# A change to a kernel

A Trainium2 kernel in raw Bass. Each change is traced through the code before it is run; then its result is given, and at the end why.

## The inputs

From the reference program:

~~~python
kernel_name = 'mk_xattn_ffn_d2_seqx_r4_6f47c1'
~~~

The reference program's inputs, by name, type and shape:

~~~text
x: float32 [16, 256, 512]
ctx_2048: float32 [16, 256, 512]
L0_xattn_Wi: float32 [1536, 16]
L0_xattn_bi: float32 [16]
L0_xattn_Wf: float32 [1536, 16]
L0_xattn_bf: float32 [16]
L0_xattn_ln_scale: float32 [512]
L0_ffn_gate_weight: float32 [32, 512]
L0_ffn_gate_up_proj: float32 [32, 384, 512]
L0_ffn_down_proj: float32 [32, 512, 192]
L0_ffn_merge_groups: int32 [32]
L0_ffn_dominant_experts: int32 [8]
L1_xattn_ssm_kernel: float32 [32, 512]
L1_xattn_D: float32 [32]
L1_ffn_gate_w: float32 [512, 7]
L1_ffn_expert_bias: float32 [7]
L1_ffn_shared_w1: float32 [1, 512, 512]
L1_ffn_shared_w2: float32 [1, 256, 512]
L1_ffn_routed_w1: float32 [7, 512, 512]
L1_ffn_routed_w2: float32 [7, 256, 512]
~~~

## The kernel

This version passes the check below. Parts that the changes do not touch are left out, as marked.

~~~python
import itertools
from contextlib import ExitStack
import concourse.bass as bass
from concourse import mybir
F32 = mybir.dt.float32
BF16 = mybir.dt.bfloat16
I32 = mybir.dt.int32
U32 = mybir.dt.uint32
F32R = mybir.dt.float32r
ALU = mybir.AluOpType
ACT = mybir.ActivationFunctionType
AX = mybir.AxisListType.X
P = 128
BANK = 512
class Queue:
    def __init__(self, engine, step):
        self.run, self.step, self.steps, self.passed = engine, step, 0, {}
    def wait_ge(self, sem, value):
        if value > self.passed.get(id(sem), 0):
            self.run.wait_ge(sem, value)
            self.passed[id(sem)] = value
    def settle(self, ins):
        ins.then_inc(self.step, 1)
        self.steps += 1
        self.wait_ge(self.step, self.steps)
class Banks:
    def __init__(self, filled, emptied):
        self.filled, self.emptied = filled, emptied
# ... lines 29 to 32 left out
    def at(self, *key):
        bank, n = self.place[key]
        return bank, self.filled[bank], self.emptied[bank], n
# ... lines 36 to 48 left out
def build_program(nc, io, shapes):
    B, S, D = shapes["x"]
    T = B * S
    KT = D // P
    NH = shapes["bi"][0]
    DH = D // NH
    NE, NG = shapes["gate_weight"][0], shapes["dominant"][0]
# ... lines 56 to 62 left out
    ST = S // P
# ... lines 64 to 70 left out
    PAIRS = NH // 2
# ... lines 72 to 74 left out
    with main:
        named = {}
        def signal(name):
            if name not in named:
                named[name] = main.enter_context(nc.semaphore(name))
            return named[name]
# ... lines 81 to 84 left out
        sp = Queue(nc.sync, signal("sp_step"))
        psum = main.enter_context(nc.psum_tensor("psum", [P, 8 * BANK], F32))
        bank_t = [psum[:, i * BANK:(i + 1) * BANK] for i in range(8)]
        banks = Banks([signal(f"bank{i}_filled") for i in range(8)], [signal(f"bank{i}_emptied") for i in range(8)])
# ... lines 89 to 94 left out
        def sbuf(ctx, name, shape, dt=F32):
            return ctx.enter_context(nc.sbuf_tensor(name, shape, dt))
        ident = sbuf(main, "ident", [P, P])
# ... lines 98 to 103 left out
        ident_made = signal("ident_made")
        dve.run.memset(minus_half[:, :], -0.5)
        dve.run.memset(ident[:, :], 0.0).then_inc(ident_zeroed, 1)
        pool.wait_ge(ident_zeroed, 1)
        pool.run.affine_select(out=ident[:, :], in_=ident[:, :], compare_op=ALU.not_equal,
                               fill=1.0, base=0, pattern=[[-1, P]], channel_multiplier=1).then_inc(ident_made, 1)
        pool.wait_ge(ident_made, 1)
        pe.wait_ge(ident_made, 1)
        ln_variance = signal("ln_variance")
        ln_inverse = signal("ln_inverse")
        norms = itertools.count(1)
        def norm_statistics(src, n, at=0):
# ... lines 116 to 122 left out
        def norm_inverse(n, nth, at=0):
# ... lines 124 to 130 left out
        with both:
# ... lines 132 to 218 left out
            def gate_up_high(b, half, jl):
# ... lines 220 to 224 left out
                act.run.copy(a_t[0][:, jl, :], th[jl % 2][:, :]).then_inc(act_high, 1)
            def gate_up_dve(b, half, jl):
# ... lines 227 to 232 left out
                dve.run.tensor_tensor(tj, tj, t5, ALU.mult).then_inc(emptied, 1)
                dve.wait_ge(emptied, n + 1)
            def share_dve(b, half, jl):
# ... lines 236 to 238 left out
                dve.run.scalar_tensor_tensor(tj, tj, 0.5, bank_t[bank][:, 0:S], ALU.mult, ALU.mult).then_inc(emptied, 1)
            def gate_low_dve(b, half, jl):
# ... lines 241 to 245 left out
                dve.run.tensor_tensor(a_t[1][:, jl, :], tj, a_t[0][:, jl, :].bitcast(F32), ALU.subtract).then_inc(act_low, 1)
            def down_pe(b, half, i):
# ... lines 248 to 250 left out
                for jl in range(JH):
                    pe.wait_ge(act_low, (half * B + b) * JH + jl + 1)
# ... lines 253 to 259 left out
            one = ExitStack()
            with one:
# ... lines 262 to 267 stand in the diff
                ln_s = sb1("ln_s", [P, D])
# ... lines 269 to 275 stand in the diff
                pick = sb1("pick", [P, 2, NI], BF16)
                zero = sb1("zero_f", [NH, S])
                XB = ST * D
                RAW = KT * 2 * FI
                x_all = sb1("x_all", [P, 3 * XB + RAW])
                x_t = [x_all[:, i * XB:(i + 1) * XB].rearrange("p (t d) -> p t d", t=ST) for i in range(4)]
                stages = [x_all[:, 3 * XB:3 * XB + RAW]]
                CB, VB, EB = KT * S, ST * NH * VW, 2 * 3 * P
                spare = sb1("operands", [P, 4 * CB + 2 * VB + 3 * EB + XB])
                c_t = [spare[:, i * CB:(i + 1) * CB].rearrange("p (k n) -> p k n", k=KT) for i in range(2)]
                q_t = [spare[:, (2 + i) * CB:(3 + i) * CB].rearrange("p (k n) -> p k n", k=KT) for i in range(2)]
                v_tok = [spare[:, 4 * CB + i * VB:4 * CB + (i + 1) * VB].rearrange("p (t h c) -> p t h c", t=ST, h=NH)
# ... lines 288 to 293 left out
                fg = sb1("fg", [NH, S])
                ig = sb1("ig", [NH, S])
                la = sb1("la", [NH, S])
                gm = sb1("gm", [GW, S])
                nm = sb1("nm", [NH, S])
                parts = sb1("parts", [GW, 3, S], BF16)
                mg = [sb1(f"mg{i}", [P, 2, S], BF16) for i in range(2)]
                h_t = sb1("h_t", [P, ST, NH, VW])
                us = sb1("us", [P, ST, NH, DH])
# ... lines 303 to 308 stand in the diff
                top = sb1("top", [P, ST, 8])
                nmx = sb1("nmx", [P, ST])
                ex = sb1("ex", [P, ST, NE])
                rep = sb1("rep", [P, ST, NE])
                ssum = sb1("ssum", [P, ST])
                ex3 = sb1("ex3", [P, ST, 3, NE], BF16)
                hs = hsq[:, :, :, :].rearrange("p t h c -> p (t h c)")
                n_if = 3 * KT * 2 * NH
                wif_raw = hs[:, 0:n_if].rearrange("p (c k n) -> p c k n", c=3, k=KT)
                wr_raw = hs[:, n_if:n_if + KT * NE].rearrange("p (k n) -> p k n", k=KT)
# ... lines 319 to 321 left out
                xp = [us[:, :, :, :].rearrange("p t h c -> p t (h c)"), hsq[:, :, :, :].rearrange("p t h c -> p t (h c)"), x_t[2]]
                xn3 = spare[:, 0:XB].rearrange("p (t d) -> p t d", t=ST)
                xn3_t = [spare[:, (1 + i) * XB:(2 + i) * XB].rearrange("p (k n) -> p k n", k=KT) for i in range(2)]
                stage2_loaded = [signal(f"stage2_loaded{i}") for i in range(len(stages2))]
# ... lines 326 to 331 stand in the diff
                    if b < 2:
                        sp.wait_ge(x_moved[b], 32 * len(range(b, B, 4)))
# ... lines 334 to 338 left out
                def fetch_partial(b):
                    sp.wait_ge(x_moved[b % 4], 32 * (b // 4 + 1))
                    if b < 2:
                        sp.wait_ge(xn_ready, B)
                    elif b == 2:
                        sp.wait_ge(x_moved[2], 32 * len(range(2, B, 4)))
# ... lines 345 to 349 left out
                c_loaded = signal("c_loaded")
# ... lines 351 to 357 left out
                setup_zeroed = signal("setup_zeroed")
                patterns_made = signal("patterns_made")
# ... lines 360 to 365 stand in the diff
                xn_ready = signal("xn_ready")
                xn3_ready = signal("xn3_ready")
# ... lines 368 to 372 left out
                decay_exp = signal("decay_exp")
                masked = signal("masked")
# ... lines 375 to 380 stand in the diff
                h_inverse = signal("h_inverse")
                xt_high = signal("xt_high")
# ... lines 383 to 406 stand in the diff
                    yield [("weighted", a, 7)]
                order = operands(0)
                for b in range(B + 2):
                    if b == B:
                        order.append(("fetch_weights", b))
                    for n, slot in enumerate(slots(b)):
                        for stage in slot:
                            if b == B + 1 and stage[0] == "down" and stage[2] == 0:
                                order += [("weights2", i) for i in range(GH)]
                            if 0 <= stage[1] < B:
                                order.append(stage)
                        if b < 2 and n % 2 and 3 * b + n // 2 < GH + JH // PER and n < 6:
                            order.append(("weights", 3 * b + n // 2))
# ... lines 420 to 426 stand in the diff
                    elif name == "weighted":
                        banks.plan((name, *at, b), 4)
                    elif name in ("router", "logits", "turn_shares"):
                        banks.plan((name, b), 7)
                    elif name == "gate_up":
                        banks.plan((name, b, 0, at[0]), 5 + (at[0] % 2 if b >= B - 2 else at[0] == 1))
# ... lines 433 to 438 left out
                def pair_filled(engine, n):
                    if n >= 0:
                        bank, filled, emptied, m = banks.at("weighted", n % PAIRS, n // PAIRS)
                        engine.wait_ge(filled, m + 1)
                def head_rows(h):
                    return slice(h % 4 * DH, (h % 4 + 1) * DH)
                def tensor_attention():
                    pe.wait_ge(setup_made, 1)
# ... lines 447 to 450 left out
                    def all_emptied(stage, b):
                        for t in range(ST):
                            bank, filled, emptied, n = banks.at(stage, b, t)
                            pe.wait_ge(emptied, n + 1)
# ... lines 455 to 466 left out
                    def decays(b, p, piece):
# ... lines 468 to 479 left out
                    for name, b, *at in order:
                        if name == "turn_query":
# ... lines 482 to 485 left out
                            pe.wait_ge(xq_ready, b + 1)
                            for k in range(KT):
# ... lines 488 to 510 stand in the diff
                            pe.wait_ge(emptied, n)
                            pe.wait_ge(norm_log, b + 1)
                            for t in range(ST):
                                ins = pe.run.transpose(bank_t[bank][:, t * NH:(t + 1) * NH], nm[:, t * P:(t + 1) * P],
                                                       ident[0:NH, 0:NH])
# ... lines 516 to 525 left out
                        elif name == "step":
# ... lines 527 to 534 left out
                            for piece in range(2):
                                if s > 0:
                                    scores(b, s - 1, piece)
                                if s < PAIRS:
                                    decays(b, s, piece)
                        elif name == "weighted":
# ... lines 541 to 547 stand in the diff
                            for j in range(2):
                                for st, blk, tt in ((0, 0, 0), (1, 2, 0), (1, 1, 1)):
                                    ins = pe.run.matmul(hv[:, st, j, :], c[:, j, blk * P:(blk + 1) * P],
                                                        v_tok[b % 2][:, tt, 2 * p + j, :], start=(blk != 1), stop=(blk != 2))
                            ins.then_inc(filled, 1)
                        elif name == "turn_x":
# ... lines 554 to 593 left out
                def scalar_attention():
                    act.wait_ge(router_loaded, 64)
                    act.run.copy(w_router[0][:, :, :], wr_raw[:, :, :]).then_inc(router_high, 1)
                    pieces = dict(weight_pieces(0, stages))
                    pieces2 = dict(weight_pieces(1, stages2))
                    for name, b, *at in order:
                        if name == "weights2":
# ... lines 601 to 604 left out
                            for src, parts_ in pieces2[b]:
                                act.run.copy(parts_[0], src).then_inc(weight_high, 1)
                        elif name == "weights":
                            act.wait_ge(stage_loaded[0], loaded_by(b, 1))
                            for src, parts_ in pieces[b]:
                                act.run.copy(parts_[0], src).then_inc(weight_high, 1)
                        elif name == "turn_query":
                            t = at[0]
                            bank, filled, emptied, n = banks.at(name, b, t)
# ... lines 614 to 626 stand in the diff
                            act.run.activation(la[:, :], la[:, :], ACT.Ln, bias=1.0).then_inc(decay_log, 1)
                        elif name == "norms":
# ... lines 629 to 633 left out
                        elif name == "rows":
                            bank, filled, emptied, n = banks.at(name, b)
                            act.wait_ge(filled, n + 1)
                            act.wait_ge(decay_made, 2 * PAIRS * (b - 1))
                            act.run.copy(mg[b % 2][:, :, :], bank_t[bank].rearrange("p (a n) -> p a n", a=2)).then_inc(emptied, 1)
# ... lines 639 to 644 left out
                        elif name == "weighted":
# ... lines 646 to 651 left out
                            act.run.copy(h_t[:, :, 2 * p:2 * p + 2, :],
                                         bank_t[bank][:, 0:ST * 2 * VW].rearrange("p (t h c) -> p t h c", t=ST, h=2)
                                         ).then_inc(emptied, 1)
                        elif name == "sums":
# ... lines 656 to 661 stand in the diff
                            bank, filled, emptied, n = banks.at(name, b, i)
                            act.wait_ge(filled, n + 1)
                            act.run.copy(xn_t1[0][:, :, i * P:(i + 1) * P],
                                         bank_t[bank].rearrange("p (k n) -> p k n", k=KT)).then_inc(xt_high, 1)
                        elif name == "router":
                            bank, filled, emptied, n = banks.at(name, b)
                            act.wait_ge(filled, n + 1)
                            act.run.copy(lgt_s[:, :], bank_t[bank][0:NE, 0:S]).then_inc(emptied, 1)
# ... lines 670 to 678 left out
                        elif name == "gate_up":
                            gate_up_act(b, 0, at[0])
                        elif name == "gate_low":
                            gate_up_high(b, 0, at[0])
                def vector_attention():
                    def per_head(a):
                        return a[:, :, :].unsqueeze(3).broadcast_to([P, ST, NH, DH])
# ... lines 686 to 702 stand in the diff
                        for c in range(3):
                            dve.run.tensor_copy(
                                row_of[:, a, c, :].rearrange("p (r n) -> p r n", n=DH)[:, :, c * NI:(c + 1) * NI],
                                ident_b[0:GW, lo:lo + NH].rearrange("p (i r) -> p r i", r=4))
                    dve.settle(dve.run.tensor_reduce(head_sum[:, :], ident_b[0:NH, 0:NH].rearrange("p (i r) -> p i r", r=4),
                                                     AX, ALU.add))
                    dve.run.tensor_copy(head_in[:, :], head_sum[:, :])
                    dve.wait_ge(gate_w_loaded, 64)
                    for lo in (0, NH):
                        at_ = 32 if lo else 0
                        dve.run.tensor_copy(w_if[:, 0, :, at_:at_ + NH], wif_raw[:, 0, :, lo:lo + NH])
                        ins = dve.run.tensor_tensor(w_if[:, 1, :, at_:at_ + NH], wif_raw[:, 1, :, lo:lo + NH],
                                                    wif_raw[:, 2, :, lo:lo + NH], ALU.add)
                    ins.then_inc(setup_made, 1)
                    dve.wait_ge(router_loaded, 64)
                    dve.settle(dve.run.tensor_copy(merge_f[:, :], merge_i[:, :]))
# ... lines 719 to 725 stand in the diff
                    dve.wait_ge(ssm_loaded, 32)
                    dve.settle(dve.run.memset(pad, 0.0))
# ... lines 728 to 730 left out
                    for name, b, *at in order:
                        x = x_t[b % 4]
                        if name == "weights2":
                            dve.wait_ge(stage2_loaded[b], loaded_by(b, len(stages2)))
                            for m, (src, parts_) in enumerate(pieces2[b]):
                                dve.wait_ge(weight_high, SPLITS + splits_before(b) + m + 1)
                                dve.run.tensor_tensor(parts_[1], src, parts_[0].bitcast(F32), ALU.subtract).then_inc(weight_low, 1)
                        elif name == "weights":
                            dve.wait_ge(stage_loaded[0], loaded_by(b, 1))
                            for m, (src, parts_) in enumerate(pieces[b]):
                                dve.wait_ge(weight_high, splits_before(b) + m + 1)
                                dve.run.tensor_tensor(parts_[1], src, parts_[0].bitcast(F32), ALU.subtract).then_inc(weight_low, 1)
# ... lines 743 to 745 left out
                        elif name == "apply_x":
                            dve.wait_ge(ln_inverse, norm_no["normalise_x", b])
                            if b:
                                bank, filled, emptied, n = banks.at("turn_query", b - 1, ST - 1)
                                dve.wait_ge(filled, n + 1)
                            for i in range(ST):
                                ins = dve.run.tensor_scalar(xq[:, i, :], x[:, i, :], mv[:, i, 0:1], rstd[:, i:i + 1],
                                                            ALU.subtract, ALU.mult)
                            ins.then_inc(xq_ready, 1)
                        elif name == "gates":
                            bank, filled, emptied, n = banks.at(name, b)
# ... lines 757 to 766 stand in the diff
                                for key in (("norms", b - 1), ("rows", b - 1)):
                                    bank, filled, emptied, n = banks.at(*key)
                                    dve.wait_ge(filled, n + 1)
                            dve.settle(dve.run.scalar_tensor_tensor(la[:, :], fg[:, :], 0.0, la[:, :], ALU.min, ALU.subtract))
                            dve.settle(dve.run.tensor_tensor_scan(fg[:, :], la[:, :], zero[:, :], 0.0, ALU.add, ALU.add))
                            dve.settle(dve.run.tensor_tensor(gm[0:NH, :], ig[:, :], fg[:, :], ALU.subtract))
                            dve.settle(dve.run.tensor_tensor_scan(gm[32:32 + NH, :], gm[0:NH, :], gm[0:NH, :], -3.0e38,
                                                                  ALU.max, ALU.max))
                            dve.run.scalar_tensor_tensor(nm[:, :], fg[:, :], -1.0, gm[32:32 + NH, :], ALU.mult,
                                                         ALU.subtract).then_inc(norm_log, 1)
# ... lines 777 to 785 left out
                        elif name == "step" and at[0] > 0:
# ... lines 787 to 790 left out
                            dve.run.scalar_tensor_tensor(c, psum[:, 2 * BANK:4 * BANK].rearrange("p (j c) -> p j c", j=2)[
                                :, :, 0:3 * P], float(DH) ** -0.5, c, ALU.mult, ALU.mult).then_inc(scored, 1)
# ... lines 793 to 803 left out
                        elif name == "spread":
                            dve.wait_ge(h_squared, b + 1)
                            dve.settle(dve.run.tensor_reduce(va[:, :, :], hsq[:, :, :, :], AX, ALU.add))
                            dve.run.scalar_tensor_tensor(va[:, :, :], va[:, :, :], 1.0 / DH, den[:, :, :], ALU.mult,
                                                         ALU.add).then_inc(h_summed, 1)
# ... lines 809 to 826 left out
                        elif name == "turn_x":
# ... lines 828 to 831 left out
                            dve.run.tensor_tensor(xn_t1[1][:, :, i * P:(i + 1) * P],
                                                  bank_t[bank].rearrange("p (k n) -> p k n", k=KT),
                                                  xn_t1[0][:, :, i * P:(i + 1) * P].bitcast(F32), ALU.subtract).then_inc(emptied, 1)
                        elif name == "logits":
# ... lines 836 to 839 left out
                            dve.run.tensor_tensor(lg[:, :, :], tv, nmx[:, :].unsqueeze(2).broadcast_to([P, ST, NE]),
                                                  ALU.subtract).then_inc(emptied, 1)
# ... lines 842 to 873 left out
                def gpsimd_attention():
# ... lines 875 to 879 left out
                    for name, b, *at in order:
                        if name == "normalise_x":
# ... lines 882 to 887 stand in the diff
                            diag = e_t[n % 3][:, :, 0:2 * P]
                            pool.run.affine_select(out=diag, in_=diag, compare_op=ALU.is_ge, fill=0.0, base=0,
                                                   pattern=[[0, 2], [0, 2], [1, P]], channel_multiplier=-1).then_inc(masked, 1)
                        elif name == "sums":
# ... lines 892 to 897 stand in the diff
                        elif name == "spread":
                            pool.wait_ge(h_summed, b + 1)
# ... lines 900 to 902 left out
                def sync_attention():
                    def load_batch(b):
# ... lines 905 to 909 left out
                        if b >= 2:
                            sp.wait_ge(score_made, 2 * PAIRS * (b - 1))
                        sp.run.dma_start(c_t[b % 2][:, :, :], ctr[:, :, b * S:(b + 1) * S]).then_inc(c_loaded, 16)
                    sp.run.dma_start(wif_raw[:, :, :, :], io["w_if"].rearrange("(c k p) n -> p c k n", p=P, c=3)
                                     ).then_inc(gate_w_loaded, 16)
                    sp.run.dma_start(b_if[0:NH, :], io["bi"].rearrange("(n a) -> n a", a=1)).then_inc(gate_w_loaded, 16)
                    sp.run.dma_start(b_if[32:32 + NH, :], io["bf"].rearrange("(n a) -> n a", a=1)).then_inc(gate_w_loaded, 16)
# ... lines 917 to 919 left out
                    for name, b, *at in order:
                        if name == "load":
                            load_batch(b)
                            if b == 0:
                                sp.run.dma_start(dom[:, :], io["dominant"].rearrange("(a n) -> a n", a=1)).then_inc(dom_loaded, 16)
                                sp.run.dma_start(wr_raw[:, :, :], io["gate_weight_t"].rearrange("(k p) n -> p k n", p=P)
                                                 ).then_inc(router_loaded, 16)
                                for c in range(3):
                                    sp.run.dma_start(merge_i[c * NE:(c + 1) * NE, :], io["merge"].rearrange("(n a) -> n a", a=1)
                                                     ).then_inc(router_loaded, 16)
                                sp.run.dma_start(lag0, io["ssm"][:, 0:8]).then_inc(ssm_loaded, 16)
                                sp.run.dma_start(dskip, io["skip"].rearrange("(n a) -> n a", a=1)).then_inc(ssm_loaded, 16)
# ... lines 932 to 937 stand in the diff
                        elif name == "fetch_weights":
                            bank, filled, emptied, n = banks.at("weighted", PAIRS - 1, B - 1)
# ... lines 940 to 989 left out
                def tensor_second():
                    pe.wait_ge(decay_exp, B * PAIRS)
                    pe.wait_ge(scored, B * PAIRS)
# ... lines 993 to 1042 left out
                def vector_second():
                    for name, b, *at in order2:
                        if name == "turn":
                            for i in range(ST):
# ... lines 1047 to 1049 left out
                                dve.run.tensor_tensor(xn_t2[b % 2][1][:, :, i * P:(i + 1) * P],
                                                      bank_t[bank].rearrange("p (k n) -> p k n", k=KT),
                                                      xn_t2[b % 2][0][:, :, i * P:(i + 1) * P].bitcast(F32),
                                                      ALU.subtract).then_inc(emptied, 1)
# ... lines 1054 to 1079 left out
                def sync_second():
# ... lines 1081 to 1095 left out
                    for i in range(4):
                        sp.wait_ge(x_moved[i], 32 * len(range(i, B, 4)))
                    for i in range(3):
                        sp.wait_ge(xp_moved[i], 32 * len(range(i, B, 3)))
                    for i in range(2):
                        sp.wait_ge(q3_stored[i], 16 * len(range(i, B, 2)))
# ... lines 1102 to 1126 left out
        with cc:
# ... lines 1128 to 1234 left out
            def scalar_convolution():
                def prepare(g):
# ... lines 1237 to 1247 left out
                    act.run.copy(qx[g % 2][:, :, :, HR:15], q[:, :, :, 0:HR - 1]).then_inc(windowed, 1)
                def copy_unit(n):
# ... lines 1250 to 1253 left out
                    act.run.copy(yx[n % 2][:, :, 0:12], y[:, :, 20:4 * HR]).then_inc(copied, 1)
                def normalise(r):
# ... lines 1256 to 1277 left out
            def vector_convolution():
                dve.run.memset(fill[:, :], 0.0).then_inc(fill_zeroed, 1)
                def near_terms(n):
# ... lines 1281 to 1290 left out
                    dve.run.tensor_tensor(window(f, 4, [[HR * HR, KB], [4 * HR, 2], [HR, 4]]),
                                          far.unsqueeze(2).broadcast_to([P, KB, 2, 4]),
                                          window(q, 4, [[16, KB], [4, 2], [1, 4]]), ALU.mult).then_inc(near_done, 1)
                def sum_terms(n):
# ... lines 1295 to 1298 left out
                    dve.run.tensor_reduce(q, terms[n % 2][:, :, :, :], AX, ALU.add).then_inc(summed, 1)
# ... lines 1300 to 1318 left out
                for turn in turns:
# ... lines 1320 to 1328 left out
                    elif kind == "logits":
                        dve.wait_ge(logits_made, n + 1)
                        dve.wait_ge(gate_loaded, 32)
                        dve.run.tensor_tensor(aff[:, n * BLK:(n + 1) * BLK, :],
                                              bank_t[set_of[turn] * KT][:, 0:BLK * ER].rearrange("p (t n) -> p t n", n=ER),
                                              eb[:, :].unsqueeze(1).broadcast_to([P, BLK, ER]), ALU.add).then_inc(logits_read, 1)
# ... lines 1335 to 1338 left out
            def gpsimd_convolution():
                def pair_products(g):
# ... lines 1341 to 1346 left out
                    pool.run.tensor_tensor(out[:, :, 4 * HR:NP_], k[:, :, 0:4], k[:, :, 4:8], ALU.mult).then_inc(multiplied, 1)
                def crossed_terms(n):
# ... lines 1349 to 1352 left out
                    pool.run.tensor_tensor(window(terms[n % 2][:, :, :, :], 5, [[HR * HR, KB], [HR, HR], [1, 3]]),
                                           window(yx[n % 2][:, :, :], 3, [[44, KB], [4, HR], [3, 3]]),
                                           window(qx[g % 2][:, n % 2, :, :], 5, [[16, KB], [1, HR], [1, 3]]),
                                           ALU.mult).then_inc(crossed, 1)
                def inverse(r):
# ... lines 1358 to 1360 left out
                    pool.run.tensor_tensor(less_mean[r % 2][:, :], less_mean[r % 2][:, :], row_rstd[r % 2][:, :], ALU.mult).then_inc(row_norm_inverse, 1)
# ... lines 1362 to 1372 left out
            def sync_convolution():
# ... lines 1374 to 1412 left out
                for n in range(N):
                    if n == 4:
                        fetch_queries(1)
                        sp.run.dma_start(gw[:, :, :], io["gate_w"].rearrange("(k p) n -> p k n", p=P)).then_inc(gate_loaded, 16)
                        sp.run.dma_start(eb[:, :], io["expert_bias"].rearrange("(a n) -> a n", a=1).broadcast_to([P, ER])
                                         ).then_inc(gate_loaded, 16)
                    if n == 8:
                        sp.wait_ge(fill_zeroed, 1)
                        sp.run.dma_start(rows_d[T:T + P, :], fill[:, :]).then_inc(fill_stored, 16)
                        sp.run.dma_start(io["out"][T:T + P, :], fill[:, 0:D]).then_inc(fill_stored, 16)
# ... lines 1423 to 1451 left out
        with dd:
# ... lines 1453 to 1747 left out
            def scalar_late():
# ... lines 1749 to 1752 left out
                def high(call, f, c0, w, read_by):
# ... lines 1754 to 1758 left out
                    act.run.copy(hidden_t[0][:, f, c0:c0 + w], pr[:, 0:w]).then_inc(hidden_high, 1)
                for name, *at in order:
                    if name == "turn":
                        bank, filled, emptied, n = banks.at(name, *at)
                        act.wait_ge(filled, n + 1)
                        act.run.copy(rows[:, at[0], :], bank_t[bank]).then_inc(emptied, 1)
                    elif name == "weights":
                        n, i = at
                        src, parts = piece_of(n, i)
# ... lines 1768 to 1774 left out
                        act.run.copy(parts[0], src).then_inc(expert_high, 1)
# ... lines 1776 to 1781 left out
                    elif name == "split":
# ... lines 1783 to 1790 left out
                        act.run.copy(xts[blk % 2][0][:, :, j * P:(j + 1) * P], turned(i)).then_inc(split_high, 1)
# ... lines 1792 to 1816 left out
            def vector_late():
# ... lines 1818 to 1829 left out
                def product_dve(call, f, w):
# ... lines 1831 to 1835 left out
                    dve.run.tensor_tensor(pr[:, 0:w], sg[f][:, 0:w], bank_t[bank][:, 0:w], ALU.mult).then_inc(emptied, 1)
                def low_dve(call, f, c0, w):
# ... lines 1838 to 1840 left out
                    dve.run.tensor_tensor(hidden_t[1][:, f, c0:c0 + w], pr[:, 0:w], hidden_t[0][:, f, c0:c0 + w].bitcast(F32),
                                          ALU.subtract).then_inc(hidden_low, 1)
                def decide(i):
                    bank, filled, emptied, n = banks.at("total", i)
                    dve.wait_ge(filled, n + 1)
                    dve.run.tensor_scalar(refused[:, :], bank_t[bank][0:Q, 0:1], float(CAP) - 0.5, float(1 << BITS[i]),
                                          ALU.is_lt, ALU.mult).then_inc(emptied, 1)
# ... lines 1848 to 1851 left out
                for name, *at in order:
                    if name == "weights":
                        n, i = at
                        src, parts = piece_of(n, i)
                        dve.wait_ge(expert_loaded, 32 * (n + 1))
                        dve.wait_ge(expert_high, n * PIECES + i + 1)
                        dve.run.tensor_tensor(parts[1], src, parts[0].bitcast(F32), ALU.subtract).then_inc(expert_low, 1)
# ... lines 1859 to 1945 left out
                    elif name == "hot":
# ... lines 1947 to 1956 left out
                        dve.run.tensor_tensor(hot_lo[c % 2][:, :, :], slot_b[:, 0, n].unsqueeze(2).broadcast_to(shape),
                                              col_lo[:, :].unsqueeze(1).broadcast_to(shape), ALU.is_equal).then_inc(hot_made, 1)
# ... lines 1959 to 1987 left out
                    elif name == "slot_turn":
# ... lines 1989 to 1993 left out
                        dve.run.tensor_tensor(xts[e % 2][1][:, :, i * P:i * P + n],
                                              bank_t[bank].rearrange("p (k n) -> p k n", k=KT)[:, :, 0:n],
                                              xts[e % 2][0][:, :, i * P:i * P + n].bitcast(F32), ALU.subtract).then_inc(emptied, 1)
# ... lines 1997 to 2000 left out
                    elif name == "routed":
# ... lines 2002 to 2008 left out
                        dve.run.tensor_scalar(yg[i][0:n, :], bank_t[bank][0:n, :], xg[e % SETS * NT + i][0:n, D + e:D + e + 1], None,
                                              ALU.mult).then_inc(emptied, 1)
# ... lines 2011 to 2102 left out
def kernel(**inputs):
# ... lines 2104 to 2107 left out
    B, S, D = a["x"].shape
    T = B * S
    NH = a["L0_xattn_bi"].shape[0]
    ctx = a["ctx_2048"].reshape(T, D)
    ctx_t = np.ascontiguousarray(ctx.T)
    CH = a["L1_xattn_ssm_kernel"].shape[0]
# ... lines 2114 to 2120 stand in the diff
        "gate_weight_t": np.ascontiguousarray(a["L0_ffn_gate_weight"].T),
        "gate_up_t": np.ascontiguousarray(a["L0_ffn_gate_up_proj"].transpose(0, 2, 1)),
        "down_t": np.ascontiguousarray(a["L0_ffn_down_proj"].transpose(0, 2, 1)),
# ... lines 2124 to 2131 left out
    io = {k: nc.dram_tensor("in_" + k, list(v.shape), mybir.dt.from_np(v.dtype), kind="ExternalInput").ap()
          for k, v in arrays.items()}
    io["out"] = nc.dram_tensor("out_x", [T + 128, D], F32, kind="ExternalOutput").ap()
# ... lines 2135 to 2140 left out
~~~

## The check

Each version is built for the chip and then run in the instruction-level simulator with its race detector on. The run must end, and the outputs must be finite and agree with the reference within bounds. A version can fail by a data race, a semaphore race, a deadlock, NaN or inf, wrong values, a read of memory that it has not written, or a refusal by the build. The simulator fills memory that was never written with NaN and refuses most reads of bytes that still belong to an earlier tile. The race detector takes semaphore waits and drains, with what follows from them, as order. Queue order serves between TensorE's matmuls and transposes, except in the row-tile case below; on another engine it does not order a compute instruction's write after an earlier compute instruction's read, whatever the distance. It also counts as data races, when nothing orders them, two engines on one PSUM bank and 32-partition quadrant, reads included; two matmuls from different row tiles of one tiling mode into one bank and quadrant; and two Pool instructions in which different Q7 cores both read or both write the same 16 partitions, the cores being counted from each operand's start partition. A wait on an engine's compute instruction covers its earlier compute instructions. Most reads of SBUF or PSUM bytes last written under another tensor's name are refused, padding included.

## Change 1, to the kernel above

~~~diff
--- before.py
+++ after.py
@@ -262,6 +262,7 @@
                 def sb1(name, shape, dt=F32):
                     return sbuf(one, name, shape, dt)
                 GW = 32 + NH
+                GROUP = 64
                 NI = NH // 4
                 w_if = sb1("w_if", [P, 2, KT, GW])
                 b_if = sb1("b_if", [GW, 1])
@@ -269,7 +270,6 @@
                 w_router = [sb1(f"w_router_{c}", [P, KT, NE], F32R) for c in "hl"]
                 merge_i = sb1("merge_i", [3 * NE, 1], I32)
                 merge_f = sb1("merge_f", [3 * NE, 1])
-                centring = sb1("centring", [P, P])
                 row_of = sb1("row_of", [GW, 2, 3, P], BF16)
                 head_sum = sb1("head_sum", [NH, NI])
                 head_in = sb1("head_in", [NH, NI], BF16)
@@ -303,6 +303,7 @@
                 hsq = sb1("hsq", [P, ST, NH, DH])
                 den = sb1("den", [P, ST, NH])
                 va = sb1("va", [P, ST, NH])
+                vm = sb1("vm", [P, ST, NH])
                 en_tok = [sb1(f"en_tok{i}", [P, ST, NH]) for i in range(2)]
                 lgt_s = sb1("lgt_s", [NE, S])
                 lg = sb1("lg", [P, ST, NE])
@@ -326,6 +327,9 @@
                 xl_loaded = [signal(f"xl_loaded{i}") for i in range(2)]
                 xp_moved = [signal(f"xp{i}_loaded_then_stored") for i in range(3)]
                 xr = io["x"].rearrange("(b t p) d -> b p t d", p=P, t=ST)
+                vr = io["ctx"].rearrange("(b t p) (h c) -> b p t h c", p=P, t=ST, h=NH)
+                def raw_values(b):
+                    return hsq if b else us
                 ctr = io["ctx_t"].rearrange("(k p) n -> p k n", p=P)
                 def fetch_normalised(b):
                     sp.wait_ge(xn2_stored, 16 * (b + 1))
@@ -360,6 +364,7 @@
                 group_ready = signal("group_ready")
                 router_high = signal("router_high")
                 setup_made = signal("setup_made")
+                router_split = signal("router_split")
                 pick_summed = signal("pick_summed")
                 pick_ready = signal("pick_ready")
                 xq_ready = signal("xq_ready")
@@ -375,6 +380,9 @@
                 score_made = signal("score_made")
                 scored = signal("scored")
                 den_ready = signal("den_ready")
+                values_loaded = signal("values_loaded")
+                values_summed = signal("values_summed")
+                values_ready = signal("values_ready")
                 h_squared = signal("h_squared")
                 h_scaled = signal("h_scaled")
                 h_summed = signal("h_summed")
@@ -383,24 +391,24 @@
                 logits_exp = signal("logits_exp")
                 shares_ready = signal("shares_ready")
                 def operands(b):
-                    return [("load", b), ("normalise_x", b), ("apply_x", b), ("turn_query", b, 0), ("turn_query", b, 1),
-                            ("values", b, 0), ("gates", b), ("values", b, 1), ("decays", b), ("parts", b), ("norms", b),
+                    return [("load", b), ("load_values", b), ("normalise_x", b), ("apply_x", b), ("turn_query", b, 0),
+                            ("turn_query", b, 1), ("gates", b), ("sum_values", b), ("values", b), ("decays", b), ("parts", b), ("norms", b),
                             ("rows", b)]
                 def slots(b):
                     a, e, f, o = b, b - 1, b - 2, b + 1
                     yield [("step", a, 0), ("sums", e), ("gate_up", f, 0), ("turn_shares", f), ("load", o)]
                     yield [("step", a, 1), ("share", f, 0), ("spread", e), ("gate_low", f, 0), ("gate_up", f, 1),
                            ("share", f, 1)]
-                    yield [("step", a, 2), ("weighted", a, 0), ("normalise_x", o), ("gate_low", f, 1), ("gate_up", f, 2),
+                    yield [("step", a, 2), ("weighted", a, 0), ("load_values", o), ("normalise_x", o), ("gate_low", f, 1), ("gate_up", f, 2),
                            ("share", f, 2)]
                     yield [("step", a, 3), ("weighted", a, 1), ("apply_x", o), ("residual", e), ("gate_low", f, 2),
                            ("gate_up", f, 3), ("share", f, 3)]
                     yield [("step", a, 4), ("weighted", a, 2), ("statistics", e), ("turn_query", o, 0), ("gate_low", f, 3),
                            ("gate_up", f, 4), ("share", f, 4), ("turn_query", o, 1)]
-                    yield [("step", a, 5), ("weighted", a, 3), ("normalise", e), ("values", o, 0), ("gate_low", f, 4),
+                    yield [("step", a, 5), ("weighted", a, 3), ("normalise", e), ("sum_values", o), ("gate_low", f, 4),
                            ("gate_up", f, 5), ("share", f, 5)]
                     yield [("step", a, 6), ("weighted", a, 4), ("turn_x", e, 0), ("turn_x", e, 1), ("gates", o)]
-                    yield [("step", a, 7), ("weighted", a, 5), ("gate_low", f, 5), ("values", o, 1), ("router", e),
+                    yield [("step", a, 7), ("weighted", a, 5), ("gate_low", f, 5), ("values", o), ("router", e),
                            ("decays", o), ("down", f, 0), ("parts", o)]
                     yield [("step", a, 8), ("norms", o), ("weighted", a, 6), ("logits", e), ("down", f, 1),
                            ("store_x2", f), ("rows", o), ("shares", e)]
@@ -420,7 +428,7 @@
                 order += [("weights2", GH + i) for i in range(JH // PER)]
                 norm_no = {}
                 for name, b, *at in order:
-                    if name in ("turn_query", "values", "turn_x"):
+                    if name in ("turn_query", "turn_x"):
                         banks.plan((name, b, at[0]), (7, 5)[at[0]] if name == "turn_x" else 6)
                     elif name in ("gates", "norms", "rows"):
                         banks.plan((name, b), 6)
@@ -488,23 +496,17 @@
                                 ins = pe.run.transpose(bank_t[bank][:, k * P:(k + 1) * P], xq[:, t, k * P:(k + 1) * P],
                                                        ident[:, :])
                             ins.then_inc(filled, 1)
-                        elif name == "values":
-                            t = at[0]
-                            bank, filled, emptied, n = banks.at(name, b, t)
-                            pe.wait_ge(emptied, n)
-                            pe.wait_ge(c_loaded, 16 * (b + 1))
-                            for k in range(KT):
-                                ins = pe.run.matmul(bank_t[bank][:, k * P:(k + 1) * P], c_t[b % 2][:, k, t * P:(t + 1) * P],
-                                                    centring[:, :], start=True, stop=True)
-                            ins.then_inc(filled, 1)
                         elif name == "gates":
                             bank, filled, emptied, n = banks.at(name, b)
                             pe.wait_ge(emptied, n)
                             all_emptied("turn_query", b)
+                            pe.wait_ge(c_loaded, 16 * (b + 1))
                             for k in range(2 * KT):
                                 src = q_t[b % 2] if k < KT else c_t[b % 2]
-                                ins = pe.run.matmul(bank_t[bank][0:GW, 0:S], w_if[:, k // KT, k % KT, :], src[:, k % KT, :],
-                                                    start=(k == 0), stop=(k == 2 * KT - 1))
+                                at_ = k % 2 * GROUP
+                                ins = pe.run.matmul(bank_t[bank][at_:at_ + GW, 0:S], w_if[:, k // KT, k % KT, :],
+                                                    src[:, k % KT, :], start=(k < 2), stop=(k >= 2 * KT - 2),
+                                                    tile_position=(0, at_))
                             ins.then_inc(filled, 1)
                         elif name == "norms":
                             bank, filled, emptied, n = banks.at(name, b)
@@ -541,7 +543,7 @@
                             p = at[0]
                             bank, filled, emptied, n = banks.at(name, p, b)
                             pe.wait_ge(emptied, n)
-                            all_emptied("values", b)
+                            pe.wait_ge(values_ready, b + 1)
                             pe.wait_ge(scored, b * PAIRS + p + 1)
                             hv = bank_t[bank][:, 0:ST * 2 * VW].rearrange("p (t h c) -> p t h c", t=ST, h=2)
                             c = e_t[(b * PAIRS + p) % 3]
@@ -614,13 +616,6 @@
                             act.wait_ge(filled, n + 1)
                             act.run.copy(q_t[b % 2][:, :, t * P:(t + 1) * P],
                                          bank_t[bank].rearrange("p (k n) -> p k n", k=KT)).then_inc(emptied, 1)
-                        elif name == "values":
-                            t = at[0]
-                            bank, filled, emptied, n = banks.at(name, b, t)
-                            act.wait_ge(filled, n + 1)
-                            pair_filled(act, (b - 1) * PAIRS - 1)
-                            act.run.copy(v_tok[b % 2][:, t, :, 0:DH], bank_t[bank].rearrange("p (h c) -> p h c", c=DH)
-                                         ).then_inc(emptied, 1)
                         elif name == "gates":
                             act.wait_ge(decay_abs, b + 1)
                             act.settle(act.run.activation(la[:, :], la[:, :], ACT.Exp, scale=-1.0))
@@ -656,6 +651,7 @@
                             bank, filled, emptied, n = banks.at("weighted", PAIRS - 1, b)
                             act.wait_ge(emptied, n + 1)
                             act.wait_ge(h_summed, b)
+                            act.wait_ge(values_ready, min(b + 2, B))
                             act.run.activation(hsq[:, :, :, :], h_t[:, :, :, 0:DH], ACT.Square).then_inc(h_squared, 1)
                         elif name == "turn_x":
                             i = at[0]
@@ -686,17 +682,11 @@
                     dve.run.memset(zero[:, :], 0.0)
                     dve.run.memset(gm[:, :], 0.0)
                     dve.run.memset(row_of[:, :, :, :], 0.0)
-                    dve.run.memset(centring[:, :], 0.0)
                     for v in v_tok:
                         dve.run.memset(v[:, :, :, DH:VW], 1.0)
                     dve.run.memset(w_if[:, :, :, :], 0.0)
                     dve.run.memset(ident_b[:, :], 0.0).then_inc(setup_zeroed, 1)
                     dve.wait_ge(setup_zeroed, 1)
-                    for i in range(P // DH):
-                        ins = dve.run.memset(centring[i * DH:(i + 1) * DH, i * DH:(i + 1) * DH], -1.0 / DH)
-                    dve.settle(ins)
-                    dve.wait_ge(ident_made, 1)
-                    dve.run.tensor_tensor(centring[:, :], centring[:, :], ident[:, :], ALU.add)
                     dve.wait_ge(patterns_made, 2)
                     for a in range(2):
                         lo = 32 if a == 0 else 0
@@ -719,7 +709,8 @@
                     dve.run.tensor_scalar(of_group[:, :, :], of_group[:, :, :], merge_f[:, 0:1], None,
                                           ALU.is_equal).then_inc(group_ready, 1)
                     dve.wait_ge(router_high, 1)
-                    dve.run.tensor_tensor(w_router[1][:, :, :], wr_raw[:, :, :], w_router[0][:, :, :].bitcast(F32), ALU.subtract)
+                    dve.run.tensor_tensor(w_router[1][:, :, :], wr_raw[:, :, :], w_router[0][:, :, :].bitcast(F32), ALU.subtract
+                                          ).then_inc(router_split, 1)
                     dve.wait_ge(pick_summed, 1)
                     dve.run.tensor_copy(pick[:, 0, :], bank_t[7][:, 0:NI])
                     dve.run.tensor_scalar(pick[:, 1, :], bank_t[7][:, 0:NI], -1.0, None, ALU.mult).then_inc(pick_ready, 1)
@@ -757,10 +748,17 @@
                             tb = bank_t[bank]
                             dve.wait_ge(filled, n + 1)
                             dve.run.tensor_scalar(fg[:, :], tb[32:32 + NH, 0:S], b_if[32:32 + NH, 0:1], None, ALU.add)
-                            dve.run.tensor_scalar(ig[:, :], tb[0:NH, 0:S], b_if[0:NH, 0:1], None, ALU.add).then_inc(emptied, 1)
+                            dve.settle(dve.run.tensor_scalar(ig[:, :], tb[0:NH, 0:S], b_if[0:NH, 0:1], None, ALU.add))
+                            dve.run.tensor_tensor(fg[:, :], fg[:, :], tb[GROUP + 32:GROUP + GW, 0:S], ALU.add)
+                            dve.run.tensor_tensor(ig[:, :], ig[:, :], tb[GROUP:GROUP + NH, 0:S], ALU.add).then_inc(emptied, 1)
                             dve.wait_ge(emptied, n + 1)
                             dve.run.scalar_tensor_tensor(la[:, :], fg[:, :], -1.0, fg[:, :], ALU.mult, ALU.max
                                                          ).then_inc(decay_abs, 1)
+                        elif name == "sum_values":
+                            dve.wait_ge(values_loaded, 16 * (b + 1))
+                            dve.wait_ge(values_ready, b)
+                            dve.settle(dve.run.tensor_reduce(vm[:, :, :], raw_values(b)[:, :, :, :], AX, ALU.add))
+                            dve.run.tensor_scalar(vm[:, :, :], vm[:, :, :], 1.0 / DH, None, ALU.mult).then_inc(values_summed, 1)
                         elif name == "decays":
                             dve.wait_ge(decay_log, b + 1)
                             if b:
@@ -882,6 +880,12 @@
                             norm_inverse(ST, norm_no[name, b])
                         elif name == "statistics":
                             norm_inverse(ST, norm_no[name, b], ST)
+                        elif name == "values":
+                            pool.wait_ge(values_summed, b + 1)
+                            pair_filled(pool, (b - 1) * PAIRS - 1)
+                            pool.run.tensor_tensor(v_tok[b % 2][:, :, :, 0:DH], raw_values(b)[:, :, :, :],
+                                                   vm[:, :, :].unsqueeze(3).broadcast_to([P, ST, NH, DH]), ALU.subtract
+                                                   ).then_inc(values_ready, 1)
                         elif name == "step" and at[0] < PAIRS:
                             n = b * PAIRS + at[0]
                             pool.wait_ge(decay_exp, n + 1)
@@ -892,6 +896,7 @@
                             bank, filled, emptied, n = banks.at("weighted", PAIRS - 1, b)
                             pool.wait_ge(emptied, n + 1)
                             pool.wait_ge(gate_w_loaded, 64)
+                            pool.wait_ge(values_ready, 1)
                             pool.run.tensor_tensor(us[:, :, :, :], h_t[:, :, :, 0:DH],
                                                    ln_s[:, :].rearrange("p (h c) -> p h c", c=DH).unsqueeze(1).broadcast_to(
                                                        [P, ST, NH, DH]), ALU.mult).then_inc(h_scaled, 1)
@@ -932,6 +937,15 @@
                                 sp.wait_ge(ssm_padded, 1)
                                 sp.run.dma_start(kpad_d[:, P:P - 1 + L], io["ssm"][:, 1:L]).then_inc(kpad_stored, 16)
                                 sp.run.dma_start(kpad_d[:, 0:P], pad).then_inc(kpad_stored, 16)
+                        elif name == "load_values":
+                            if b == 1:
+                                sp.wait_ge(setup_made, 1)
+                                sp.wait_ge(router_split, 1)
+                            elif b:
+                                sp.wait_ge(h_summed, b - 1)
+                            if b:
+                                sp.wait_ge(values_ready, b)
+                            sp.run.dma_start(raw_values(b)[:, :, :, :], vr[b]).then_inc(values_loaded, 16)
                         elif name == "weights":
                             sp.wait_ge(weight_low, splits_before(b))
                             load_weights(0, b, stages, stage_loaded)
@@ -2114,7 +2128,7 @@
     pairs = ctx_t.reshape(D // 128, 128, 2, B // 2, CH // 2, 2, S // CH)[:, ::-1].transpose(2, 4, 1, 5, 0, 3, 6)
     arrays = {
         "x": a["x"].reshape(T, D),
-        "ctx_t": ctx_t,
+        "ctx": ctx, "ctx_t": ctx_t,
         "ctx_pairs": np.concatenate([pairs, pairs[..., 0:4]], axis=-1).reshape(CH, 128, -1),
         "w_if": np.concatenate([a["L0_xattn_Wi"], a["L0_xattn_Wf"]], axis=1),
         "bi": a["L0_xattn_bi"], "bf": a["L0_xattn_bf"], "ln_scale": a["L0_xattn_ln_scale"],
~~~

### Trace

1. Hunks in order.
- `GROUP = 64`; `centring` removed; `vm` [P, ST, NH] added.
- `vr` is a token-major view of `io["ctx"]`; `raw_values(b)` is `us` for b = 0, else `hsq`.
- New semaphores `router_split`, `values_loaded`, `values_summed`, `values_ready`.
- `order` gains `load_values` and `sum_values`; `values` becomes one stage and leaves the bank 6 plan.
- TensorE: `values` removed; `gates` splits over partitions 0 and 64 and takes the `c_loaded` wait; `weighted` waits on `values_ready`.
- ScalarE: `values` removed; `sums` waits on `values_ready`.
- VectorE: `centring` setup removed; `router_split` incremented; `gates` adds the second group; `sum_values` added.
- GpSimd: `values` writes `v_tok`; `sums` waits for `values_ready` 1.
- Sync: `load_values`. Host: `ctx` input.

2. Sizes. The slots run `weighted` 0 to 7, so PAIRS = 8, NH = 16, GW = 48. `turn_query` has t = 0, 1, so ST = 2 and S = 256. `bank_t[bank].rearrange("p (k n) -> p k n", k=KT)` fills 128-column pieces, so KT = 4, D = 512, DH = 32. `hs` holds 1024 floats per partition; `n_if` = 384. SBUF use falls: 512 bytes go, 128 come.

3. Split `gates` matmuls. k runs 0 to 7. Even k writes partitions 0:48, odd k writes 64:112; k = 0 and 1 start, k = 6 and 7 stop. Does the second start clear the first group's bits? The Trainium skill, PSUM — Partial Sum Buffer, states that a start clears the bank only on the quadrants the matmul writes. k = 0 touches quadrants 0 and 1, k = 1 quadrants 2 and 3, so the sums are independent. Both use row position 0 with 128 rows, and the column position equals the output's start partition, 64. The moving operand needs `c_loaded`, which the removed `values` block held; `pe.wait_ge(c_loaded, 16 * (b + 1))` now stands in `gates`.

4. VectorE `gates`. `dve.settle` after the `ig` write also covers the earlier `fg` write. The two new `tensor_tensor` take one SBUF input and one PSUM input, `tb[96:112]` and `tb[64:80]`: one PSUM tensor input each, starts on quadrant boundaries, both written by odd k under `filled`. `emptied` rides on the last of them, and `dve.wait_ge(emptied, n + 1)` precedes the read of `fg`. Each k lands in exactly one group, so the total is the old sum.

5. Removed waits. VectorE loses `dve.wait_ge(ident_made, 1)` and a settle. `ident` was written by GpSimd and VectorE read it only for `centring` in the printed lines. The `row_of` and `w_if` memsets stay under `setup_zeroed`. ScalarE's `pair_filled(act, (b - 1) * PAIRS - 1)` moves to GpSimd.

6. Batch 0 in `us`. The DMA has no wait and is the first printed write of `us`. VectorE reads after `values_loaded` 16, GpSimd after `values_summed` 1. The next write of `us` is GpSimd `sums` 0, behind `pool.wait_ge(values_ready, 1)`. That increment follows `values_summed`, so VectorE's reduce is covered too.

7. Batch 1 into `hsq`, over `wif_raw` and `wr_raw`. Readers of `wif_raw` end with `ins.then_inc(setup_made, 1)`. Readers of `wr_raw` are the ScalarE copy (`router_high`) and the VectorE subtract, which waits for `router_high` and increments `router_split`. Sync waits for both. Lines 319 to 321 are left out and may place further views in `hs`: `lag0`, `dskip` and `pad` are defined in no printed line. If `pad` lay there, its store under `kpad_stored` has no printed wait before this load; the printed lines do not show its home.

8. Middle trip, b = 3. `load_values` 3 stands in slots(2), slot 2. The last uses of `hsq` are the Square of `sums` 1 (slot 0) and the reduce of `spread` 1 (slot 1). `sp.wait_ge(h_summed, 2)` is met by `spread` 1's increment, which follows a settled reduce that waited for `h_squared` 2. `sp.wait_ge(values_ready, 3)` covers GpSimd's read of batch 2. For b = 2, `h_summed` 1 is `spread` 0, the same pattern.

9. Does the Square overwrite loaded values too early? `sums` e stands in slots(e + 1), slot 0. By then `hsq` holds batch e + 1, consumed at slots(e), slot 7. The wait is `min(e + 2, B)`: for e = 0 it is 2, which `values` 1 gives. For e = B - 1 it is B, the last increment. Batch e + 2 is loaded only after `h_summed` e + 1, so the Square falls between the two uses.

10. `values_loaded`. Load b is issued after `values_ready` b, which follows the wait for 16·b. One DMA is in flight at a time, so `16 * (b + 1)` can only be met by load b in full.

11. `vm`. `dve.wait_ge(values_ready, b)` orders the new reduce after GpSimd's read for b - 1. The settle orders the scaling after the reduce. All GpSimd operands are SBUF and start at partition 0, so each core keeps its own 16 partitions. The arithmetic, value minus the mean over DH = 32 per head, equals the product with identity minus 1/DH blocks.

12. `v_tok`. For b = 2 the slot was read by `weighted` of batch 0. `pair_filled(pool, 7)` waits for (`weighted`, 7, 0), the last matmul group of batch 0. For b = 0 and 1, n is negative and no wait is needed. TensorE reads after `values_ready` b + 1. The ones in columns DH:VW come from VectorE memsets that precede `values_summed` on that engine, and the bytes are disjoint from 0:DH.

13. Cycles. Every new wait names a stage earlier in `order`: `values` b - 1 and `spread` b - 2 before `load_values` b; `load_values` before `sum_values` before `values`; `values` e + 1 before `sums` e; `weighted` (7, b - 2) before `values` b. `router_split` needs `router_loaded`, issued inside `load` 0, ahead of `load_values` 1 on Sync. No loop forms.

14. Later reuse. `xp` reuses `us` and `hsq` behind `sp.wait_ge(xn_ready, B)`; the lines that raise `xn_ready` are left out, but `normalise` B - 1 comes after `spread` B - 1, which follows the Square that waited for `values_ready` B.

15. Weighing. No printed line shows a fault. The riskiest new access is the DMA of batch b into `hsq` between two Squares; `sp.wait_ge(h_summed, b - 1)` closes one side and `act.wait_ge(values_ready, min(b + 2, B))` the other. Remaining doubt rests on the unseen views of step 7 and on the build's treatment of the 48-column tile at position 64. The version is expected to pass.

Verdict before the run: it passes the check (chance of passing: 72 in 100).

### Result

The version passed the check. It also gave the right result on a Trainium2 chip.

## Why change 1 passed

A near version failed with a semaphore race:

~~~text
SemaphoreRace: DVE (I-8594) waits for semaphore $175 values_loaded >= 16, which can be met by SP (I-12264) (incremented it to 16) and also by SP (I-12284) (incremented it to 32): on hardware the wait may pass after either.
~~~

From that version to this one:

~~~diff
--- before.py
+++ after.py
@@ -393,5 +393,5 @@
                 def operands(b):
                     return [("load", b), ("load_values", b), ("normalise_x", b), ("apply_x", b), ("turn_query", b, 0),
-                            ("turn_query", b, 1), ("gates", b), ("values", b), ("decays", b), ("parts", b), ("norms", b),
+                            ("turn_query", b, 1), ("gates", b), ("sum_values", b), ("values", b), ("decays", b), ("parts", b), ("norms", b),
                             ("rows", b)]
                 def slots(b):
@@ -406,5 +406,5 @@
                     yield [("step", a, 4), ("weighted", a, 2), ("statistics", e), ("turn_query", o, 0), ("gate_low", f, 3),
                            ("gate_up", f, 4), ("share", f, 4), ("turn_query", o, 1)]
-                    yield [("step", a, 5), ("weighted", a, 3), ("normalise", e), ("gate_low", f, 4),
+                    yield [("step", a, 5), ("weighted", a, 3), ("normalise", e), ("sum_values", o), ("gate_low", f, 4),
                            ("gate_up", f, 5), ("share", f, 5)]
                     yield [("step", a, 6), ("weighted", a, 4), ("turn_x", e, 0), ("turn_x", e, 1), ("gates", o)]
@@ -755,5 +755,5 @@
                             dve.run.scalar_tensor_tensor(la[:, :], fg[:, :], -1.0, fg[:, :], ALU.mult, ALU.max
                                                          ).then_inc(decay_abs, 1)
-                        elif name == "load_values":
+                        elif name == "sum_values":
                             dve.wait_ge(values_loaded, 16 * (b + 1))
                             dve.wait_ge(values_ready, b)
@@ -944,4 +944,6 @@
                             elif b:
                                 sp.wait_ge(h_summed, b - 1)
+                            if b:
+                                sp.wait_ge(values_ready, b)
                             sp.run.dma_start(raw_values(b)[:, :, :, :], vr[b]).then_inc(values_loaded, 16)
                         elif name == "weights":
~~~

The easiest place to break was the single semaphore `values_loaded`, which every value load raises by 16. The Trainium skill, DMA: Bandwidth & Descriptors, warns that when two DMAs in flight share a semaphore, the later one's increments can fill the count that was meant for the earlier one.

In the near version, load 0 goes to `us` and load 1 to `hsq`, so no buffer hazard forced a wait between them. Load 1 waited only on `setup_made` and `router_split`, which VectorE raises in its setup, before its `dve.wait_ge(values_loaded, 16 * (b + 1))` for b = 0. The message shows exactly that: I-8594 waits for `values_loaded` >= 16, which I-12264 (to 16) or I-12284 (to 32) can meet. By those counts they are loads 0 and 1.

The added `sp.wait_ge(values_ready, b)` closes it. `values_ready` reaches b only after GpSimd's subtract for batch b - 1, which waits on `values_summed` b, which VectorE raises after its wait for 16·b has passed. Load b is therefore issued with no other value load in flight. The rename to `sum_values` only moves VectorE's reduce later in `order`.

The data side of `hsq` is held by `sp.wait_ge(h_summed, b - 1)` and `act.wait_ge(values_ready, min(b + 2, B))`; a version without them was not run.

The trace in hindsight. Step 10 decided it: load b follows `values_ready` b, so one DMA is in flight on `values_loaded`. Step 15 ranked the `hsq` reuse as riskiest, while the near version broke on the semaphore. Steps 7 and 14 rested on left-out lines (the home of `pad`, the source of `xn_ready`); step 5 spoke only for printed reads of `ident`, and step 2 inferred its sizes from loops and rearranges. The result settles both open doubts: the build accepts `tile_position=(0, at_)` with 48 columns at 64, and no race was reported on views inside `hs`. The right result on the chip agrees.

To carry over. When a change adds a stream of DMAs that share one completion semaphore, and the consumer waits for each load's own count (as `16 * (b + 1)` here) rather than for the total of all, check for each load that the issuing queue waits on something that follows the consumer's wait for the previous load, or that follows the previous load's own completion. The pair to test first is one that writes different buffers, as `us` and `hsq` here, since no buffer-reuse wait orders it.
